# A change to a kernel

A Trainium2 kernel in Tile for eight cores. Each change is traced through the code before it is run; then its result is given, and at the end why.

## The inputs

From the reference program:

~~~python
kernel_name = 'mk_xattn_ffn_d1_seqx_r2_f4ff48'
~~~

The reference program's inputs, by name, type and shape, before any split over the cores:

~~~text
x: bfloat16 [2, 1024, 512]
ctx_768: bfloat16 [2, 2048, 384]
L0_xattn_ln1_g: bfloat16 [512]
L0_xattn_ln1_b: bfloat16 [512]
L0_xattn_ln2_g: bfloat16 [384]
L0_xattn_ln2_b: bfloat16 [384]
L0_xattn_Wq: bfloat16 [512, 512]
L0_xattn_bq: bfloat16 [512]
L0_xattn_Wk: bfloat16 [384, 512]
L0_xattn_bk: bfloat16 [512]
L0_xattn_Wv: bfloat16 [384, 512]
L0_xattn_bv: bfloat16 [512]
L0_xattn_Wo: bfloat16 [512, 512]
L0_xattn_bo: bfloat16 [512]
L0_ffn_q_node_w: bfloat16 [15, 512]
L0_ffn_q_node_b: bfloat16 [15]
L0_ffn_q_w1: bfloat16 [16, 512, 64]
L0_ffn_q_b1: bfloat16 [16, 64]
L0_ffn_q_w2: bfloat16 [16, 64, 512]
L0_ffn_q_b2: bfloat16 [16, 512]
L0_ffn_k_node_w: bfloat16 [15, 512]
L0_ffn_k_node_b: bfloat16 [15]
L0_ffn_k_w1: bfloat16 [16, 512, 64]
L0_ffn_k_b1: bfloat16 [16, 64]
L0_ffn_k_w2: bfloat16 [16, 64, 512]
L0_ffn_k_b2: bfloat16 [16, 512]
L0_ffn_v_node_w: bfloat16 [15, 512]
L0_ffn_v_node_b: bfloat16 [15]
L0_ffn_v_w1: bfloat16 [16, 512, 64]
L0_ffn_v_b1: bfloat16 [16, 64]
L0_ffn_v_w2: bfloat16 [16, 64, 512]
L0_ffn_v_b2: bfloat16 [16, 512]
~~~

## The kernel

This version passes the check below.

~~~python
import concourse.tile as tile
import concourse.bass as bass
from concourse import mybir
import numpy as np
from contextlib import ExitStack
from concourse.masks import make_identity
from concourse.kernels.custom_comms.operand import DstId, remote_transfer
from concourse.libnrt import (TRN2_NUM_CORES_PER_NODE, PhysicalAddress, get_dma_mask_from_physical,
                              logical_to_physical_core_id)
F32 = mybir.dt.float32
BF = mybir.dt.bfloat16
R = mybir.dt.float32r
H = mybir.dt.float16
AF = mybir.ActivationFunctionType
OP = mybir.AluOpType
AX = mybir.AxisListType
EPS = 1e-5
BIG = 1e30
GROUPS = [list(range(8))]
def input_shard_spec():
    return {"x": ("core_a", ("core_b", "hbm"), None), "ctx_768": ("core_a", ("core_b", "hbm"), None)}
def arm_phys(arm, rank):
    lg = arm.logical - arm.logical % 8 + rank
    lg = lg % TRN2_NUM_CORES_PER_NODE
    return logical_to_physical_core_id(lg, arm.node_id_4, trn_type="TRN2")
class Exchange:
    def __init__(self, tc, pieces):
        self.tc, self.pieces, self.held = tc, pieces, True
        self.block = tc.collective(replica_groups=GROUPS, shared_outs=[piece[0] for piece in pieces], sems=1 + len(pieces))
        self.cc = self.block.__enter__()
        self.passed = self.cc.remote_sem_update_broadcast(self.cc.sems[-1]).ins
    def send(self, which, everyone=True):
        cc = self.cc
        for arm in self.tc.SwitchCoreId([mybir.EngineType.Pool], n=4 * TRN2_NUM_CORES_PER_NODE):
            me = arm.logical % 8
            for i in which:
                out, src, targets, count = self.pieces[i]
                taken, transfers = 0, []
                for rank, dst, engines in targets(me):
                    phys = arm_phys(arm, rank)
                    free = get_dma_mask_from_physical(arm.pa.phys, phys) & ~taken
                    mask = sum([1 << e for e in range(16) if free >> e & 1][:engines])
                    assert bin(mask).count("1") == engines
                    taken |= mask
                    pa = PhysicalAddress.from_phys(phys)
                    transfers.append(remote_transfer(dst_ids=[DstId(rid=pa.rid, pnc=pa.pnc)], dma_engine_mask=mask,
                                                     remote_sem=cc.sems[i].sem, src=src, dst=dst))
                if transfers:
                    cc.remote_dma_fused(transfers)
                if not everyone and me == 0:
                    cc.wait_inc(cc.sems[i], count, acquire=[out])
        if everyone:
            for i in which:
                cc.wait_inc(cc.sems[i], self.pieces[i][3], acquire=[self.pieces[i][0]])
        if self.held:
            cc.wait_inc(cc.sems[-1], self.passed.remote_sem_inc(), acquire=[self.pieces[-1][0]])
            self.held = False
    def close(self):
        self.block.__exit__(None, None, None)
def to_mates(mine, others):
    def to(j):
        return lambda me: [(me - me % 4 + (me - j) % 4, others[j - 1], 16)]
    return [(others[j - 1], mine, to(j), 16) for j in (1, 2, 3)]
def to_first(out, src):
    return out, src, lambda me: [(0, out[:, me - 1], 8)] if me else [], 56
def routing_tree():
    tree = np.zeros((96, 96), np.float32)
    for i in range(3):
        for leaf in range(16):
            n = 0
            for lv in range(4):
                right = leaf >> (3 - lv) & 1
                tree[32 * i + n, 32 * i + leaf] = 1.0 if right else -1.0
                n = 2 * n + 1 + right
    return tree
def kernel(tc, ins, outs):
    with ExitStack() as es:
        es.enter_context(tc.manual_schedule())
        emit(tc, ins, outs, es)
def emit(tc, ins, outs, es):
    nc = tc.nc
    V, S, G, T = nc.vector, nc.scalar, nc.gpsimd, nc.tensor
    x = ins["x"]
    ctx = ins["ctx_768"]
    def W(n):
        h = ins["L0_xattn_" + n]
        return h[tuple(slice(None) for _ in h.shape)]
    def F(t, n):
        h = ins["L0_ffn_" + t + "_" + n]
        return h[tuple(slice(None) for _ in h.shape)]
    sb = es.enter_context(tc.tile_pool(name="sb", bufs=1))
    wk = es.enter_context(tc.tile_pool(name="wk", bufs=2))
    ps = es.enter_context(tc.tile_pool(name="ps", bufs=8, space=bass.MemoryType.PSUM))
    ea_cm = tc.tile_pool(name="ea", bufs=1)
    ea = ea_cm.__enter__()
    def pst(shape, dt=F32):
        return ps.tile(shape, dt, name="pb", tag="pb")
    def flat(tile3):
        return tile3[:].rearrange("p a b -> p (a b)")
    def tile_t(t):
        return slice(128 * t, 128 * t + 128)
    S.preload_act_table_set("natural_log_exp_and_others")
    rows = sb.tile([6, 512], BF, name="rows")
    V.memset(rows[:], 0.0)
    xt = sb.tile([128, 2, 512], BF, name="xt")
    cx = ea.tile([128, 4, 384], BF, name="cx")
    wqb = ea.tile([128, 4, 512], BF, name="wqb")
    wkb = ea.tile([128, 3, 512], BF, name="wkb")
    wvb = ea.tile([128, 3, 512], BF, name="wvb")
    wob = ea.tile([128, 4, 512], BF, name="wob")
    row1 = sb.tile([1, 512], BF, name="row1")
    def load_row(dst, n):
        nc.sync.dma_start(out=dst, in_=W(n).rearrange("(a d) -> a d", a=1))
    for t in range(2):
        nc.sync.dma_start(out=xt[:, t], in_=x[0][128 * t:128 * t + 128, :])
    load_row(row1[:], "ln1_g")
    nc.sync.dma_start(out=wkb[:], in_=W("Wk").rearrange("(k p) e -> p k e", p=128))
    nc.sync.dma_start(out=cx[:, 0:2], in_=ctx[0][0:256].rearrange("(t p) d -> p t d", p=128))
    nc.sync.dma_start(out=wqb[:], in_=W("Wq").rearrange("(k p) e -> p k e", p=128))
    nc.sync.dma_start(out=cx[:, 2:4], in_=ctx[0][256:512].rearrange("(t p) d -> p t d", p=128))
    for i, (n, c) in enumerate([("ln1_b", 512), ("bq", 512), ("ln2_g", 384), ("ln2_b", 384), ("bv", 512), ("bo", 512)]):
        load_row(rows[i:i + 1, 0:c], n)
    nc.sync.dma_start(out=wvb[:], in_=W("Wv").rearrange("(k p) e -> p k e", p=128))
    nc.sync.dma_start(out=wob[:], in_=W("Wo").rearrange("(k p) e -> p k e", p=128))
    idb = sb.tile([128, 128], BF, name="idb")
    make_identity(nc, idb[:])
    xho = ea.tile([128, 4, 384], H, name="xho")
    xhTo = ea.tile([128, 3, 512], H, name="xhTo")
    x1T = ea.tile([128, 2, 4, 256], BF, name="x1T")
    qT = ea.tile([128, 2, 4, 256], BF, name="qT")
    wkT = ea.tile([128, 4, 384], BF, name="wkT")
    Sc = ea.tile([128, 2, 2048], F32, name="Sc")
    uT = ea.tile([128, 2, 3, 256], H, name="uT")
    xhTm = [ea.tile([128, 3, 512], H, name="xhTm%d" % j) for j in range(3)]
    xhm = [ea.tile([128, 4, 384], H, name="xhm%d" % j) for j in range(3)]
    PT = ea.tile([128, 2, 16, 128], H, name="PT")
    Pm = ea.tile([128, 2, 2048], H, name="Pm")
    warm = sb.tile([128, 512], BF, name="warm")
    V.memset(warm[:], 0.0)
    idf = sb.tile([128, 128], F32, name="idf")
    V.tensor_copy(idf[:], idb[:])
    idh = sb.tile([128, 128], H, name="idh")
    V.tensor_copy(idh[:], idb[:])
    eps1 = sb.tile([128, 1], F32, name="eps1")
    V.memset(eps1[:], EPS * EPS)
    eps2 = sb.tile([128, 1], F32, name="eps2")
    V.memset(eps2[:], EPS)
    ones = sb.tile([1, 128], BF, name="ones")
    V.memset(ones[:], 1.0)
    nodw = sb.tile([96, 512], BF, name="nodw")
    nodb = sb.tile([1, 96], BF, name="nodb")
    b1r = sb.tile([24, 128], BF, name="b1r")
    b2m = {t: sb.tile([96, 512], BF, name="b2m" + t) for t in "qkv"}
    V.memset(nodw[:], 0.0)
    V.memset(nodb[:], 0.0)
    for t in "kvq":
        V.memset(b2m[t][:], 0.0)
    for i, t in enumerate("kvq"):
        nc.sync.dma_start(out=nodw[32 * i:32 * i + 15, :], in_=F(t, "node_w"))
        nc.sync.dma_start(out=nodb[:, 32 * i:32 * i + 15], in_=F(t, "node_b").rearrange("(a d) -> a d", a=1))
        nc.sync.dma_start(out=b1r[8 * i:8 * i + 8, :], in_=F(t, "b1").rearrange("l h -> (l h)").rearrange("(j p) -> j p", p=128))
        nc.sync.dma_start(out=b2m[t][32 * i:32 * i + 16, :], in_=F(t, "b2"))
    treef = sb.tile([96, 96], F32, name="treef")
    table = nc.inline_tensor(routing_tree())
    nc.sync.dma_start(out=treef[:], in_=table[:, :])
    w1 = {t: sb.tile([128, 4, 16, 64], BF, name="w1" + t) for t in "kvq"}
    w2 = {t: sb.tile([128, 8, 512], BF, name="w2" + t) for t in "kvq"}
    def load_w(t):
        for k in range(4):
            nc.sync.dma_start(out=w1[t][:, k], in_=F(t, "w1")[:, 128 * k:128 * k + 128, :].rearrange("l p h -> p l h"))
        nc.sync.dma_start(out=w2[t][:], in_=F(t, "w2").rearrange("l h o -> (l h) o").rearrange("(k p) o -> p k o", p=128))
    def stats(src, out_mv):
        st = wk.tile([128, 6], F32, name="st", tag="st", bufs=4)
        V.bn_stats(out=st[:], in_=src)
        V.bn_aggr(out=out_mv, in_=st[:])
    p = pst([128, 512])
    for i in range(9):
        T.matmul(p[:], warm[:, 0:128], warm[:], start=True, stop=True)
    vecb = sb.tile([128, 4, 8], BF, name="vecb")
    vecf = sb.tile([128, 4, 8], F32, name="vecf")
    g1, g2 = vecf[:, :, 0], vecf[:, :, 3]
    cmv = sb.tile([128, 4, 2], F32, name="cmv")
    crs = sb.tile([128, 4], F32, name="crs")
    cnb = sb.tile([128, 4], F32, name="cnb")
    xmv = sb.tile([128, 2, 2], F32, name="xmv")
    xr = sb.tile([128, 2], F32, name="xr")
    xn = wk.tile([128, 2, 512], F32, name="xn", tag="xn", bufs=1)
    def ctx_rstd(sl):
        S.activation(crs[:, sl], cmv[:, sl, 1], AF.Ln, bias=eps2[:])
        S.activation(crs[:, sl], crs[:, sl], AF.Exp, scale=-0.5)
    def ctx_shift(sl):
        V.scalar_tensor_tensor(cnb[:, sl], cmv[:, sl, 0], -1.0, crs[:, sl], op0=OP.mult, op1=OP.mult)
    def ctx_norm(i):
        G.tensor_scalar(xho[:, i, :], cx[:, i, :], crs[:, i:i + 1], cnb[:, i:i + 1], op0=OP.mult, op1=OP.add)
    xnb = sb.tile([128, 1], F32, name="xnb")
    for t in range(2):
        stats(xt[:, t, :], xmv[:, t, :])
    S.activation(xr[:], xmv[:, :, 1], AF.Ln, bias=eps1[:], scale=1.0 + EPS)
    S.activation(xr[:], xr[:], AF.Exp, scale=-0.5)
    V.scalar_tensor_tensor(xnb[:], xmv[:, 1, 0:1], -1.0, xr[:, 1:2], op0=OP.mult, op1=OP.mult)
    V.tensor_scalar(xn[:, 0, :], xt[:, 0, :], xmv[:, 0, 0:1], xr[:, 0:1], op0=OP.subtract, op1=OP.mult)
    S.activation(xn[:, 1, :], xt[:, 1, :], AF.Identity, scale=xr[:, 1:2], bias=xnb[:])
    for e in range(0, 4, 2):
        p = pst([128, 2, 384], BF)
        for ee in range(2):
            for k in range(3):
                T.transpose(p[:, ee, 128 * k:128 * k + 128], wkb[:, k, tile_t(e + ee)], idb[:])
        (V.tensor_copy if e == 0 else S.copy)(wkT[:, e:e + 2, :], p[:])
    pr = pst([128, 4, 16], BF)
    for k in range(4):
        T.transpose(pr[:, k, 0:1], row1[:, 128 * k:128 * k + 128], idb[0:1, 0:1])
    V.tensor_copy(vecf[:, :, 0], pr[:, :, 0])
    px = [pst([128, 2, 256]) for k in range(2)]
    px = [px[k // 2][:, k % 2] for k in range(4)]
    for t in range(2):
        for k in range(4):
            T.transpose(px[k][:, tile_t(t)], xn[:, t, tile_t(k)], idf[:])
    for K in range(4):
        S.activation(x1T[:, 0, K, :], px[K], AF.Copy, scale=g1[:, K:K + 1])
    pq = [pst([128, 256]) for e in range(4)]
    def query(h, ks):
        for k in ks:
            for e in range(4):
                T.matmul(pq[e][:], wqb[:, k, tile_t(e)], x1T[:, h, k, :], start=(h == 0 and k == 0), stop=(h == 1 and k == 3))
    query(0, (0, 1))
    for k in range(4):
        T.transpose(pr[:, k, 8:14], rows[:, 128 * k:128 * k + 128], idb[0:6, 0:6])
    query(0, (2, 3))
    def x1_lo(K):
        V.scalar_tensor_tensor(x1T[:, 1, K, :], px[K], g1[:, K:K + 1], x1T[:, 0, K, :], op0=OP.mult, op1=OP.subtract)
    cst = wk.tile([128, 4, 6], F32, name="cst", tag="cst", bufs=1)
    V.bn_stats(out=cst[:, 0], in_=cx[:, 0, :])
    V.bn_stats(out=cst[:, 1], in_=cx[:, 1, :])
    V.bn_stats(out=cst[:, 2], in_=cx[:, 2, :])
    V.bn_stats(out=cst[:, 3], in_=cx[:, 3, :])
    for i in range(4):
        V.bn_aggr(out=cmv[:, i, :], in_=cst[:, i])
    V.tensor_copy(vecf[:, :, 1:7], pr[:, :, 8:14])
    V.tensor_copy(vecb[:, :, 1:7], pr[:, :, 8:14])
    x1_lo(0)
    ctx_rstd(slice(0, 4))
    bqv = sb.tile([128, 4], F32, name="bqv")
    pbq = pst([128, 4])
    for e in range(4):
        for k in range(4):
            T.matmul(pbq[:, e:e + 1], wqb[:, k, tile_t(e)], vecb[:, k, 1:2], start=(k == 0), stop=(k == 3))
    x1_lo(1)
    ctx_shift(slice(0, 4))
    ctx_norm(1)
    for i in (0, 3):
        S.activation(xho[:, i, :], cx[:, i, :], AF.Identity, scale=crs[:, i:i + 1], bias=cnb[:, i:i + 1])
    x1_lo(2)
    x1_lo(3)
    V.tensor_scalar(xho[:, 2, :], cx[:, 2, :], crs[:, 2:3], cnb[:, 2:3], op0=OP.mult, op1=OP.add)
    V.tensor_tensor(bqv[:], pbq[:], vecf[:, :, 2], op=OP.add)
    query(1, (0, 1, 2))
    for d in range(3):
        p = pst([128, 4, 128], H)
        for i in range(4):
            T.transpose(p[:, i, :], xho[:, i, 128 * d:128 * d + 128], idh[:])
        V.tensor_copy(xhTo[:, d, :], p[:].rearrange("p a b -> p (a b)"))
        if d == 1:
            query(1, (3,))
    for e in range(4):
        S.activation(qT[:, 0, e, :], pq[e][:], AF.Identity, bias=bqv[:, e:e + 1])
    ex = Exchange(tc, to_mates(flat(xhTo), [flat(m) for m in xhTm]) + to_mates(flat(xho), [flat(m) for m in xhm]))
    ex.send(range(6))
    ex.close()
    xhT, xh = [xhTo] + xhTm, [xho] + xhm
    for e in range(4):
        V.scalar_tensor_tensor(qT[:, 1, e, :], pq[e][:], bqv[:, e:e + 1], qT[:, 0, e, :], op0=OP.add, op1=OP.subtract)
    tvp = sb.tile([128, 4, 2], BF, name="tvp")
    tv = sb.tile([128, 4], F32, name="tv")
    pv = pst([128, 4])
    for e in range(4):
        for k in range(3):
            T.matmul(pv[:, e:e + 1], wvb[:, k, tile_t(e)], vecb[:, k, 4:5], start=(k == 0), stop=(k == 2))
    V.tensor_tensor(tv[:], pv[:], vecf[:, :, 5], op=OP.add)
    V.tensor_copy(tvp[:, :, 0], tv[:])
    V.tensor_tensor(tvp[:, :, 1], tv[:], tvp[:, :, 0], op=OP.subtract)
    pu = [pst([128, 256]) for d in range(3)]
    for h, order in enumerate(([(d, e) for e in range(4) for d in range(3)], [(d, e) for d in range(3) for e in range(4)])):
        for d, e in order:
            T.matmul(pu[d][:], wkT[:, e, tile_t(d)], qT[:, h, e, :], start=(h == 0 and e == 0), stop=(h == 1 and e == 3))
    for d in range(3):
        S.activation(uT[:, 0, d, :], pu[d][:], AF.Copy, scale=g2[:, d:d + 1])
        V.scalar_tensor_tensor(uT[:, 1, d, :], pu[d][:], g2[:, d:d + 1], uT[:, 0, d, :], op0=OP.mult, op1=OP.subtract)
    for t in "kvq":
        V.memset(w1[t][0:1, 0, 0, 0:1], 0.0)
        load_w(t)
    SC1 = 512 ** -0.5
    rl = sb.tile([128, 2], F32, name="rl")
    nms = {}
    x1 = sb.tile([128, 2, 512], F32, name="x1")
    xc = sb.tile([128, 2, 512], F32, name="xc")
    def cross(t, between):
        mx = wk.tile([128, 4], F32, name="mx", tag="mx")
        for c in range(4):
            p = pst([128, 512])
            for h in range(2):
                for d in range(3):
                    T.matmul(p[:], uT[:, h, d, tile_t(t)], xhT[c][:, d, :],
                             start=(h == 0 and d == 0), stop=(h == 1 and d == 2))
            V.tensor_scalar(Sc[:, t, 512 * c:512 * c + 512], p[:], SC1, None, op0=OP.mult, op1=OP.max,
                            accum_out=mx[:, c:c + 1])
            between(c)
        nm = wk.tile([128, 1], F32, name="nm", tag="nm")
        V.tensor_reduce(nm[:], mx[:], axis=AX.X, op=OP.max, negate=True)
        nms[t] = nm
    lsum = sb.tile([128, 2, 2], F32, name="lsum")
    def soft(t):
        for h in range(2):
            S.activation(Pm[:, t, 1024 * h:1024 * h + 1024], Sc[:, t, 1024 * h:1024 * h + 1024], AF.Exp,
                         bias=nms[t][:], accum_out=lsum[:, t, h:h + 1])
    def row_scale(t):
        ls = wk.tile([128, 1], F32, name="ls", tag="ls")
        V.tensor_tensor(ls[:], lsum[:, t, 0:1], lsum[:, t, 1:2], op=OP.add)
        V.reciprocal(rl[:, t:t + 1], ls[:])
    def flip(t, h):
        p = pst([128, 8, 128], H)
        for i in range(8):
            T.transpose(p[:, i, :], Pm[:, t, 1024 * h + 128 * i:1024 * h + 128 * i + 128], idh[:])
        V.tensor_copy(PT[:, t, 8 * h:8 * h + 8, :], p[:])
    po, oTs, x1p = {}, {}, {}
    def pv_half(t, h, ds=range(3)):
        if h == 0:
            po[t] = pst([128, 3, 128])
        elif 0 in ds:
            oTs[t] = wk.tile([128, 2, 3, 128], BF, name="oT", tag="oT")
        for d in ds:
            for i in range(8 * h, 8 * h + 8):
                T.matmul(po[t][:, d, :], xh[i // 4][:, i % 4, tile_t(d)], PT[:, t, i, :],
                         start=(d == 0 and i == 0), stop=(d == 2 and i == 15))
    def pair(t):
        for d in range(3):
            S.activation(oTs[t][:, 0, d], po[t][:, d], AF.Copy, scale=g2[:, d:d + 1])
        for d in range(3):
            V.scalar_tensor_tensor(oTs[t][:, 1, d], po[t][:, d], g2[:, d:d + 1], oTs[t][:, 0, d], op0=OP.mult, op1=OP.subtract)
    pvT, vTs = {}, {}
    def value(t):
        pvT[t] = [pst([128, 2, 128]) for i in range(2)]
        vTs[t] = wk.tile([128, 2, 4, 128], BF, name="vT", tag="vT")
        for i in range(2):
            for ee in range(2):
                e = 2 * i + ee
                for h in range(2):
                    for d in range(3):
                        T.matmul(pvT[t][i][:, ee, :], wvb[:, d, tile_t(e)], oTs[t][:, h, d, :], start=(ee == 0 and h == 0 and d == 0),
                                 stop=(ee == 1 and h == 1 and d == 2))
            S.copy(vTs[t][:, 0, 2 * i:2 * i + 2], pvT[t][i][:])
            if t == 0:
                value_lo(t, i)
    def value_lo(t, i):
        e = slice(2 * i, 2 * i + 2)
        V.tensor_tensor(vTs[t][:, 1, e], pvT[t][i][:], vTs[t][:, 0, e], op=OP.subtract)
    def project(t, halves):
        if halves[0] == 0:
            x1p[t] = pst([128, 512])
        for h in halves:
            for e in range(4):
                T.matmul(x1p[t][:], vTs[t][:, h, e, :], wob[:, e, :], start=(h == 0 and e == 0), stop=(h == 1 and e == 3))
    zh = sb.tile([128, 2, 512], H, name="zh")
    zl = sb.tile([128, 2, 512], H, name="zl")
    zT = sb.tile([128, 2, 4, 256], H, name="zT")
    selT = sb.tile([96, 256], H, name="selT")
    zst = {}
    def residual(t):
        V.scalar_tensor_tensor(x1[:, t, :], x1p[t][:], rl[:, t:t + 1], xc[:, t, :], op0=OP.mult, op1=OP.add)
        mv = wk.tile([128, 2], F32, name="mv", tag="mv")
        stats(x1[:, t, :], mv[:])
        zr = wk.tile([128, 1], F32, name="zr", tag="zr")
        S.activation(zr[:], mv[:, 1:2], AF.Ln, bias=eps2[:])
        S.activation(zr[:], zr[:], AF.Exp, scale=-0.5)
        zst[t] = (mv, zr)
    def znorm(t):
        mv, zr = zst[t]
        zf = wk.tile([128, 512], F32, name="zf", tag="zf")
        nmr = wk.tile([128, 1], F32, name="nmr", tag="nmr")
        V.tensor_scalar(zh[:, t, :], x1[:, t, :], mv[:, 0:1], zr[:], op0=OP.subtract, op1=OP.mult)
        V.scalar_tensor_tensor(nmr[:], mv[:, 0:1], -1.0, zr[:], op0=OP.mult, op1=OP.mult)
        S.activation(zf[:], x1[:, t, :], AF.Identity, scale=zr[:], bias=nmr[:])
        zst[t] = zf
    def znorm_lo(t):
        V.tensor_tensor(zl[:, t, :], zst[t][:], zh[:, t, :], op=OP.subtract)
    def zflip(t, h):
        zz = (zh, zl)[h]
        p = pst([128, 4, 128], H)
        for k in range(4):
            T.transpose(p[:, k, :], zz[:, t, 128 * k:128 * k + 128], idh[:])
        (S.copy if h == 1 else V.tensor_copy)(zT[:, h, :, tile_t(t)], p[:])
    rt = {}
    def route_a(t):
        pr = pst([96, 128])
        for h in range(2):
            for k in range(4):
                T.matmul(pr[:], nwT[:, k, :], zT[:, h, k, tile_t(t)], start=(h == 0 and k == 0), stop=(h == 1 and k == 3))
        bits = wk.tile([96, 128], BF, name="bits", tag="bits")
        V.tensor_scalar(bits[:], pr[:], nb[:], 0.5, op0=OP.is_ge, op1=OP.subtract)
        rt[t] = bits
    def route_b(t):
        pl = pst([96, 128])
        T.matmul(pl[:], tree[:], rt[t][:], start=True, stop=True)
        V.tensor_scalar(selT[:, tile_t(t)], pl[:], 1.75, None, op0=OP.is_ge)
    nwT = sb.tile([128, 4, 96], BF, name="nwT")
    nb = sb.tile([96, 1], F32, name="nb")
    pf = {}
    def const_row():
        pc = pst([128, 512])
        for c in range(4):
            for h in range(2):
                T.matmul(pc[:, tile_t(c)], pcp[:, h, c:c + 1].to_broadcast([128, 128]), idb[:],
                         start=(c == 0 and h == 0), stop=(c == 3 and h == 1))
        for t in range(2):
            V.tensor_tensor(xc[:, t, :], pc[:], xt[:, t, :], op=OP.add)
    b1c = sb.tile([128, 24], F32, name="b1c")
    def nodes():
        pn = pst([128, 4, 128], BF)
        for k in range(4):
            T.transpose(pn[:, k, 0:96], nodw[:, 128 * k:128 * k + 128], idb[0:96, 0:96])
        pb = pst([128, 32], BF)
        T.transpose(pb[:, 0:24], b1r[:], idb[0:24, 0:24])
        pc = pst([96, 1])
        T.matmul(pc[:], nodb[:], ones[:, 0:1], start=True, stop=True)
        return pn, pb, pc
    def nodes_out(pn, pb, pc):
        V.tensor_copy(nwT[:], pn[:, :, 0:96])
        V.tensor_copy(b1c[:], pb[:, 0:24])
        V.tensor_scalar(nb[:], pc[:], -1.0, None, op0=OP.mult)
    pcv = sb.tile([128, 4], F32, name="pcv")
    pcp = sb.tile([128, 2, 4], BF, name="pcp")
    def between0(c):
        if c:
            return
        pv = pst([128, 4, 2])
        for c in range(4):
            for e in range(4):
                T.matmul(pv[:, c, :], wob[:, e, tile_t(c)], tvp[:, e, :], start=(c == 0 and e == 0), stop=(c == 3 and e == 3))
        V.tensor_tensor(pcv[:], pv[:, :, 0], vecf[:, :, 6], op=OP.add)
        V.tensor_tensor(pcv[:], pv[:, :, 1], pcv[:], op=OP.add)
        V.tensor_copy(pcp[:, 0], pcv[:])
        V.tensor_tensor(pcp[:, 1], pcv[:], pcp[:, 0], op=OP.subtract)
    def between1(c):
        if c == 0:
            const_row()
        elif c in (1, 2):
            flip(0, c - 1)
    cross(0, between0)
    soft(0)
    tree = sb.tile([96, 96], BF, name="tree")
    G.tensor_copy(tree[:], treef[:])
    cross(1, between1)
    soft(1)
    row_scale(0)
    pv_half(0, 0)
    pv_half(0, 1, (0, 1))
    flip(1, 0)
    pv_half(0, 1, (2,))
    flip(1, 1)
    pair(0)
    pv_half(1, 0)
    value(0)
    pv_half(1, 1)
    pair(1)
    project(0, (0, 1))
    value(1)
    residual(0)
    pn = nodes()
    value_lo(1, 0)
    value_lo(1, 1)
    znorm(0)
    project(1, (0,))
    zflip(0, 0)
    nodes_out(*pn)
    znorm_lo(0)
    project(1, (1,))
    row_scale(1)
    def up(ty, t, half):
        p = pst([128, 4, 128])
        for jj in range(4):
            for k in range(4):
                T.matmul(p[:, jj, :], w1[ty][:, k, 8 * half + 2 * jj:8 * half + 2 * jj + 2, :].rearrange("p a b -> p (a b)"),
                         zT[:, 0, k, tile_t(t)], start=(jj == 0 and k == 0), stop=(jj == 3 and k == 3))
        return p
    k0 = up("k", 0, 0)
    zflip(0, 1)
    residual(1)
    ea_cm.__exit__(None, None, None)
    la = es.enter_context(tc.tile_pool(name="la", bufs=1, reuse_waits="tile"))
    hTs = {t: la.tile([128, 8, 256], H, name="hT" + t) for t in "kvq"}
    kT = la.tile([128, 4, 256], H, name="kT")
    vv = la.tile([128, 2, 512], H, name="vv")
    q2 = la.tile([128, 4, 256], H, name="q2")
    kTm = [la.tile([128, 4, 256], H, name="kTm%d" % j) for j in range(3)]
    vm = [la.tile([128, 2, 512], H, name="vm%d" % j) for j in range(3)]
    parts = [(t, slice(256 * c, 256 * c + 256)) for t in range(2) for c in range(2)]
    ob_all = [la.tile([128, 7, 256], BF, name="oball%d" % i) for i in range(4)]
    ob = [la.tile([128, 256], BF, name="ob%d" % i) for i in range(4)]
    msk = [la.tile([128, 3, 8, 128], H, name="msk%d" % t) for t in range(2)]
    scr = es.enter_context(tc.tile_pool(name="dr", bufs=1, space=bass.MemoryType.DRAM))
    leaves = [scr.tile([2, 48, 128], H, name="leaves%d" % t) for t in range(2)]
    def spread(t):
        nc.sync.dma_start(out=leaves[t][:].rearrange("l r n -> r l n"), in_=selT[:, tile_t(t)])
        for nets in (slice(0, 1), slice(1, 3)):
            for l in range(2):
                src = leaves[t][l].rearrange("(i j) n -> i j n", i=3)[nets, 0:8].unsqueeze(0)
                nc.sync.dma_start(out=msk[t][64 * l:64 * l + 64, nets],
                                  in_=src.to_broadcast([64, nets.stop - nets.start, 8, 128]))
    def hidden(ty, t, half, p):
        i = 8 * "kvq".index(ty) + 4 * half
        if half == 0:
            for jj in range(4):
                S.activation(hTs[ty][:, jj, tile_t(t)], p[:, jj, :], AF.Relu, bias=b1c[:, i + jj:i + jj + 1])
        else:
            V.tensor_tensor(hTs[ty][:, 4:8, tile_t(t)], p[:], b1c[:, i:i + 4].unsqueeze(2).to_broadcast([128, 4, 128]), op=OP.add)
    def gate(ty, t):
        i = "kvq".index(ty)
        h = hTs[ty][:, 0:4, tile_t(t)]
        V.tensor_tensor(h, h, msk[t][:, i, 0:4], op=OP.mult)
        h = hTs[ty][:, 4:8, tile_t(t)]
        V.scalar_tensor_tensor(h, h, 0.0, msk[t][:, i, 4:8], op0=OP.max, op1=OP.mult)
    def out_t(ty, dst, t):
        p = pst([128, 4, 128])
        for o in range(4):
            T.matmul(p[:, o, :], b2m[ty][:, tile_t(o)], selT[:, tile_t(t)], start=True, stop=False)
            for j in range(8):
                T.matmul(p[:, o, :], w2[ty][:, j, tile_t(o)], hTs[ty][:, j, tile_t(t)], start=False, stop=(j == 7))
        if t == 0 or ty == "q":
            S.copy(dst[:, :, tile_t(t)], p[:])
        else:
            V.tensor_copy(dst[:, :, tile_t(t)], p[:])
    def out_v(t):
        p = pst([128, 512])
        T.matmul(p[:], selT[:, tile_t(t)], b2m["v"][:], start=True, stop=False)
        for j in range(8):
            T.matmul(p[:], hTs["v"][:, j, tile_t(t)], w2["v"][:, j, :], start=False, stop=(j == 7))
        if t == 0:
            S.copy(vv[:, t, :], p[:])
        else:
            V.tensor_copy(vv[:, t, :], p[:])
    def ups(ty, t):
        for half in range(2):
            hidden(ty, t, half, up(ty, t, half))
    k1 = up("k", 0, 1)
    route_a(0)
    hidden("k", 0, 0, k0)
    znorm(1)
    hidden("k", 0, 1, k1)
    v0 = up("v", 0, 0)
    route_b(0)
    spread(0)
    hidden("v", 0, 0, v0)
    znorm_lo(1)
    hidden("v", 0, 1, up("v", 0, 1))
    zflip(1, 0)
    ups("q", 0)
    zflip(1, 1)
    hidden("k", 1, 0, up("k", 1, 0))
    k1 = up("k", 1, 1)
    route_a(1)
    hidden("k", 1, 1, k1)
    hidden("v", 1, 0, up("v", 1, 0))
    route_b(1)
    spread(1)
    gate("k", 0)
    hidden("v", 1, 1, up("v", 1, 1))
    gate("v", 0)
    out_t("k", kT, 0)
    out_v(0)
    gate("q", 0)
    gate("k", 1)
    ups("q", 1)
    out_t("k", kT, 1)
    ex = Exchange(tc, to_mates(flat(kT), [flat(m) for m in kTm]) + to_mates(flat(vv), [flat(m) for m in vm])
                  + [to_first(ob_all[i][:], ob[i][:]) for i in range(4)])
    ex.send(range(3))
    gate("v", 1)
    out_t("q", q2, 0)
    out_v(1)
    ex.send(range(3, 6))
    gate("q", 1)
    ks, vs = [kT] + kTm, [vv] + vm
    P2 = [la.tile([128, 1024], H, name="P2%d" % t) for t in range(2)]
    PT2 = [la.tile([128, 8, 128], H, name="PT2%d" % t) for t in range(2)]
    ls2 = sb.tile([128, 2, 2], F32, name="ls2")
    r2 = sb.tile([128, 2], F32, name="r2")
    def scores(t):
        mx = wk.tile([128, 2], F32, name="mx2", tag="mx2")
        pp = []
        for c in range(2):
            p = pst([128, 2, 256])
            for r in range(2):
                for d in range(4):
                    T.matmul(p[:, r, :], q2[:, d, tile_t(t)], ks[2 * c + r][:, d, :], start=(d == 0), stop=(d == 3))
            V.tensor_reduce(mx[:, c:c + 1], p[:].rearrange("p a b -> p (a b)"), axis=AX.X, op=OP.max)
            pp.append(p)
        nm = wk.tile([128, 1], F32, name="nm2", tag="nm2")
        V.tensor_scalar(nm[:], mx[:, 0:1], mx[:, 1:2], -SC1, op0=OP.max, op1=OP.mult)
        for c in range(2):
            S.activation(P2[t][:, 512 * c:512 * c + 512], pp[c][:].rearrange("p a b -> p (a b)"), AF.Exp, bias=nm[:],
                         scale=SC1, accum_out=ls2[:, t, c:c + 1])
    def flip2(t, c):
        p = pst([128, 4, 128], H)
        for i in range(4):
            T.transpose(p[:, i, :], P2[t][:, 512 * c + 128 * i:512 * c + 128 * i + 128], idh[:])
        V.tensor_copy(PT2[t][:, 4 * c:4 * c + 4, :], p[:])
    def norm2(t):
        V.tensor_tensor(r2[:, t:t + 1], ls2[:, t, 0:1], ls2[:, t, 1:2], op=OP.add)
        V.reciprocal(r2[:, t:t + 1], r2[:, t:t + 1])
    def mix(i):
        t, cols = parts[i]
        p = pst([128, 256])
        for c in range(8):
            T.matmul(p[:], PT2[t][:, c, :], vs[c // 2][:, c % 2, cols], start=(c == 0), stop=(c == 7))
        V.scalar_tensor_tensor(ob[i][:], p[:], r2[:, t:t + 1], x1[:, t, cols], op0=OP.mult, op1=OP.add)
    scores(0)
    out_t("q", q2, 1)
    flip2(0, 0)
    flip2(0, 1)
    norm2(0)
    scores(1)
    mix(0)
    mix(1)
    flip2(1, 0)
    flip2(1, 1)
    norm2(1)
    mix(2)
    mix(3)
    for i in range(4):
        ex.send((6 + i,), everyone=False)
    ex.close()
    rank = nc.sync.partition_id()
    rows_out = outs[0][:, :, :].rearrange("b (r t p) d -> t p (b r) d", t=2, p=128)
    with tc.If(rank == 0):
        for i, (t, cols) in enumerate(parts):
            nc.sync.dma_start(out=rows_out[t][:, 0, cols], in_=ob[i][:])
            nc.sync.dma_start(out=rows_out[t][:, 1:8, cols], in_=ob_all[i][:])
~~~

## The check

Each version is built for the chip and then run in the instruction-level simulator with its race detector on. The run must end, and the outputs must be finite and agree with the reference within bounds. A version can fail by a data race, a semaphore race, a deadlock, NaN or inf, wrong values, a read of memory that it has not written, or a refusal by the build. The simulator fills memory that was never written with NaN and refuses most reads of bytes that still belong to an earlier tile. Tile gives a tile its slot at its first write; tiles of one tag take their slots in the order in which the code first writes them, while other ready work may be reordered; a deadlock over slots is found when the kernel is built.

## Change 1, to the kernel above

~~~diff
--- before.py
+++ after.py
@@ -115,9 +115,9 @@
         nc.sync.dma_start(out=xt[:, t], in_=x[0][128 * t:128 * t + 128, :])
     load_row(row1[:], "ln1_g")
     nc.sync.dma_start(out=wkb[:], in_=W("Wk").rearrange("(k p) e -> p k e", p=128))
-    nc.sync.dma_start(out=cx[:, 0:2], in_=ctx[0][0:256].rearrange("(t p) d -> p t d", p=128))
-    nc.sync.dma_start(out=wqb[:], in_=W("Wq").rearrange("(k p) e -> p k e", p=128))
-    nc.sync.dma_start(out=cx[:, 2:4], in_=ctx[0][256:512].rearrange("(t p) d -> p t d", p=128))
+    for h in range(2):
+        nc.sync.dma_start(out=wqb[:, 2 * h:2 * h + 2], in_=W("Wq")[256 * h:256 * h + 256, :].rearrange("(k p) e -> p k e", p=128))
+        nc.sync.dma_start(out=cx[:, 2 * h:2 * h + 2], in_=ctx[0][256 * h:256 * h + 256].rearrange("(t p) d -> p t d", p=128))
     for i, (n, c) in enumerate([("ln1_b", 512), ("bq", 512), ("ln2_g", 384), ("ln2_b", 384), ("bv", 512), ("bo", 512)]):
         load_row(rows[i:i + 1, 0:c], n)
     nc.sync.dma_start(out=wvb[:], in_=W("Wv").rearrange("(k p) e -> p k e", p=128))
@@ -174,7 +174,7 @@
         V.bn_stats(out=st[:], in_=src)
         V.bn_aggr(out=out_mv, in_=st[:])
     p = pst([128, 512])
-    for i in range(9):
+    for i in range(8):
         T.matmul(p[:], warm[:, 0:128], warm[:], start=True, stop=True)
     vecb = sb.tile([128, 4, 8], BF, name="vecb")
     vecf = sb.tile([128, 4, 8], F32, name="vecf")
@@ -192,29 +192,37 @@
         V.scalar_tensor_tensor(cnb[:, sl], cmv[:, sl, 0], -1.0, crs[:, sl], op0=OP.mult, op1=OP.mult)
     def ctx_norm(i):
         G.tensor_scalar(xho[:, i, :], cx[:, i, :], crs[:, i:i + 1], cnb[:, i:i + 1], op0=OP.mult, op1=OP.add)
-    xnb = sb.tile([128, 1], F32, name="xnb")
-    for t in range(2):
+    def x_stats(t):
         stats(xt[:, t, :], xmv[:, t, :])
-    S.activation(xr[:], xmv[:, :, 1], AF.Ln, bias=eps1[:], scale=1.0 + EPS)
-    S.activation(xr[:], xr[:], AF.Exp, scale=-0.5)
-    V.scalar_tensor_tensor(xnb[:], xmv[:, 1, 0:1], -1.0, xr[:, 1:2], op0=OP.mult, op1=OP.mult)
-    V.tensor_scalar(xn[:, 0, :], xt[:, 0, :], xmv[:, 0, 0:1], xr[:, 0:1], op0=OP.subtract, op1=OP.mult)
-    S.activation(xn[:, 1, :], xt[:, 1, :], AF.Identity, scale=xr[:, 1:2], bias=xnb[:])
-    for e in range(0, 4, 2):
+        S.activation(xr[:, t:t + 1], xmv[:, t, 1:2], AF.Ln, bias=eps1[:], scale=1.0 + EPS)
+        S.activation(xr[:, t:t + 1], xr[:, t:t + 1], AF.Exp, scale=-0.5)
+    def x_norm(t):
+        V.tensor_scalar(xn[:, t, :], xt[:, t, :], xmv[:, t, 0:1], xr[:, t:t + 1], op0=OP.subtract, op1=OP.mult)
+    def wk_flip(e):
         p = pst([128, 2, 384], BF)
         for ee in range(2):
             for k in range(3):
                 T.transpose(p[:, ee, 128 * k:128 * k + 128], wkb[:, k, tile_t(e + ee)], idb[:])
-        (V.tensor_copy if e == 0 else S.copy)(wkT[:, e:e + 2, :], p[:])
+        return p
+    def x_flip(t):
+        for k in range(4):
+            T.transpose(px[k][:, tile_t(t)], xn[:, t, tile_t(k)], idf[:])
     pr = pst([128, 4, 16], BF)
+    px = [pst([128, 2, 256]) for k in range(2)]
+    px = [px[k // 2][:, k % 2] for k in range(4)]
     for k in range(4):
         T.transpose(pr[:, k, 0:1], row1[:, 128 * k:128 * k + 128], idb[0:1, 0:1])
+    x_stats(0)
+    x_stats(1)
+    x_norm(0)
     V.tensor_copy(vecf[:, :, 0], pr[:, :, 0])
-    px = [pst([128, 2, 256]) for k in range(2)]
-    px = [px[k // 2][:, k % 2] for k in range(4)]
-    for t in range(2):
-        for k in range(4):
-            T.transpose(px[k][:, tile_t(t)], xn[:, t, tile_t(k)], idf[:])
+    x_norm(1)
+    pw0 = wk_flip(0)
+    x_flip(0)
+    pw1 = wk_flip(2)
+    x_flip(1)
+    V.tensor_copy(wkT[:, 0:2, :], pw0[:])
+    S.copy(wkT[:, 2:4, :], pw1[:])
     for K in range(4):
         S.activation(x1T[:, 0, K, :], px[K], AF.Copy, scale=g1[:, K:K + 1])
     pq = [pst([128, 256]) for e in range(4)]
@@ -222,45 +230,41 @@
         for k in ks:
             for e in range(4):
                 T.matmul(pq[e][:], wqb[:, k, tile_t(e)], x1T[:, h, k, :], start=(h == 0 and k == 0), stop=(h == 1 and k == 3))
-    query(0, (0, 1))
+    def x1_lo(K):
+        V.scalar_tensor_tensor(x1T[:, 1, K, :], px[K], g1[:, K:K + 1], x1T[:, 0, K, :], op0=OP.mult, op1=OP.subtract)
+    query(0, range(4))
     for k in range(4):
         T.transpose(pr[:, k, 8:14], rows[:, 128 * k:128 * k + 128], idb[0:6, 0:6])
-    query(0, (2, 3))
-    def x1_lo(K):
-        V.scalar_tensor_tensor(x1T[:, 1, K, :], px[K], g1[:, K:K + 1], x1T[:, 0, K, :], op0=OP.mult, op1=OP.subtract)
+    query(1, (0, 1, 2))
     cst = wk.tile([128, 4, 6], F32, name="cst", tag="cst", bufs=1)
-    V.bn_stats(out=cst[:, 0], in_=cx[:, 0, :])
-    V.bn_stats(out=cst[:, 1], in_=cx[:, 1, :])
-    V.bn_stats(out=cst[:, 2], in_=cx[:, 2, :])
-    V.bn_stats(out=cst[:, 3], in_=cx[:, 3, :])
+    for i in range(4):
+        if i >= 2:
+            x1_lo(i - 2)
+        V.bn_stats(out=cst[:, i], in_=cx[:, i, :])
     for i in range(4):
         V.bn_aggr(out=cmv[:, i, :], in_=cst[:, i])
+    ctx_rstd(slice(0, 4))
+    x1_lo(2)
+    ctx_shift(slice(0, 4))
+    ctx_norm(1)
+    S.activation(xho[:, 0, :], cx[:, 0, :], AF.Identity, scale=crs[:, 0:1], bias=cnb[:, 0:1])
     V.tensor_copy(vecf[:, :, 1:7], pr[:, :, 8:14])
     V.tensor_copy(vecb[:, :, 1:7], pr[:, :, 8:14])
-    x1_lo(0)
-    ctx_rstd(slice(0, 4))
+    x1_lo(3)
+    for i in (2, 3):
+        V.tensor_scalar(xho[:, i, :], cx[:, i, :], crs[:, i:i + 1], cnb[:, i:i + 1], op0=OP.mult, op1=OP.add)
     bqv = sb.tile([128, 4], F32, name="bqv")
     pbq = pst([128, 4])
     for e in range(4):
         for k in range(4):
             T.matmul(pbq[:, e:e + 1], wqb[:, k, tile_t(e)], vecb[:, k, 1:2], start=(k == 0), stop=(k == 3))
-    x1_lo(1)
-    ctx_shift(slice(0, 4))
-    ctx_norm(1)
-    for i in (0, 3):
-        S.activation(xho[:, i, :], cx[:, i, :], AF.Identity, scale=crs[:, i:i + 1], bias=cnb[:, i:i + 1])
-    x1_lo(2)
-    x1_lo(3)
-    V.tensor_scalar(xho[:, 2, :], cx[:, 2, :], crs[:, 2:3], cnb[:, 2:3], op0=OP.mult, op1=OP.add)
     V.tensor_tensor(bqv[:], pbq[:], vecf[:, :, 2], op=OP.add)
-    query(1, (0, 1, 2))
+    query(1, (3,))
     for d in range(3):
         p = pst([128, 4, 128], H)
         for i in range(4):
             T.transpose(p[:, i, :], xho[:, i, 128 * d:128 * d + 128], idh[:])
         V.tensor_copy(xhTo[:, d, :], p[:].rearrange("p a b -> p (a b)"))
-        if d == 1:
-            query(1, (3,))
     for e in range(4):
         S.activation(qT[:, 0, e, :], pq[e][:], AF.Identity, bias=bqv[:, e:e + 1])
     ex = Exchange(tc, to_mates(flat(xhTo), [flat(m) for m in xhTm]) + to_mates(flat(xho), [flat(m) for m in xhm]))
~~~

### Trace

1. The hunks in the diff's order.
 - Loads: `wqb` now arrives as two halves, interleaved with the two `cx` halves. Buffers `wqb`, `cx`.
 - Warm-up: nine matmuls become eight, into one `pb` tile.
 - Normalisation of x: `x_stats(t)` and `x_norm(t)` replace the joint code. `xnb` is gone. `wk_flip` returns its PSUM tile, `x_flip` writes `px`, and `pr` and `px` are created earlier. Buffers `xmv`, `xr`, `xn`, `wkT`, `vecf`, tag `pb`.
 - Query and context: `query(0, range(4))` comes first, then the `pr` transposes, then `query(1, (0, 1, 2))`. The `bn_stats` loop now carries `x1_lo(0)` and `x1_lo(1)`. `x1_lo(2)`, `x1_lo(3)`, the `xho` rows and `bqv` move. `query(1, (3,))` leaves the `d` loop. Buffers `x1T`, `pq`, `pbq`, `cst`, `cmv`, `crs`, `cnb`, `xho`.

2. Loads. For h=0, `wqb[:, 0:2]` receives rows 0 to 255 of Wq, and "(k p) e -> p k e" gives k of 2. For h=1, `wqb[:, 2:4]` receives rows 256 to 511. The `cx` slices are 0:2 and 2:4 with the same row ranges. All four k and all four context tiles are covered, and the shapes [128, 2, 512] and [128, 2, 384] match.

3. Warm-up. Each matmul has `start=True, stop=True` and nothing reads the tile, so eight or nine gives the same data.

4. Does any surviving line read `xnb`? Its only uses were the removed `scalar_tensor_tensor` and the removed Identity activation. The new `x_norm(1)` is a `V.tensor_scalar` with subtract then mult on `xmv[:, 1, 0:1]` and `xr[:, 1:2]`. Both are [128, 1] fp32 scalars, which VectorE accepts. `x_stats(0)` and `x_stats(1)` write `xmv` and `xr` before `x_norm(0)` and `x_norm(1)` read them. `eps1` was set by the earlier memset. `x_flip(0)` reads `xn[:, 0]` after `x_norm(0)`, and `x_flip(1)` reads `xn[:, 1]` after `x_norm(1)`.

5. Is `px` named before `x_flip` runs? `x_flip` is defined earlier, but it is first called after both `px` assignments, so the name resolves.

6. Slots of tag `pb`, eight banks. First writes in code order are: warm tile 1, `pr` 2 (the `row1` transposes), `pw0` 3, the two `px` tiles 4 and 5 (`x_flip(0)`), `pw1` 6, `pq` 7 to 10, `pbq` 11, and the three `xhTo` tiles 12 to 14.
 Can `pq[2]` and `pq[3]` get a bank? The warm tile has no reader and is finished. `pw0` and `pw1` are emptied by `V.tensor_copy(wkT[:, 0:2, :], pw0[:])` and `S.copy(wkT[:, 2:4, :], pw1[:])`, both ahead of the queries.
 Live at that point are `pr`, two `px` and four `pq`, seven banks, and `pbq` makes eight. Allocation from a pool of free slots therefore has a place for each. A strict rotation would give tile 10 the bank of `pr`, which is still awaited by transposes later on the same TensorE queue. The documented allocator draws from free slots, so that cycle is not assumed.
 Tiles 12 to 14 need `pr`, `px` or `pbq` back. Their last readers (`vecb` copy, `x1_lo(3)`, the `bqv` add) are all issued earlier.

7. Accumulation in `pq`. Each `pq[e]` is a [128, 256] fp32 tile in its own bank. `start` is true only at h=0, k=0, and `stop` only at h=1, k=3. The sequence h=0 k=0..3, h=1 k=0..2, then h=1 k=3 keeps one group per bank. The Trainium skill's PSUM page states that a matmul without the first flag adds where the written bit is set, so the eight partial products sum. The flags are sound.

8. The operands of those matmuls. `query` reads `x1T[:, h, k, :]`. For h=0 the four writes are `S.activation(x1T[:, 0, K, :], px[K], ...)`, issued before `query(0, range(4))`.
 For h=1, who writes `x1T[:, 1, k, :]`? The only writer is `x1_lo(K)`: `V.scalar_tensor_tensor(x1T[:, 1, K, :], px[K], ...)`.
 Its calls by hand: the new loop has i=0 and i=1 with no call, i=2 with `x1_lo(0)`, i=3 with `x1_lo(1)`. Then `x1_lo(2)` follows `ctx_rstd`, and `x1_lo(3)` follows the `vecb` copy.
 Now the reads: `query(1, (0, 1, 2))` stands directly after the `pr` transposes and before `cst = wk.tile(...)`, hence before the loop. Moving the `def x1_lo` above it does not call it.

9. Could dependency tracking still put `x1_lo(0)` first? Tile derives RAW, WAR and WAW edges from the access history as instructions are traced. When the k=0 matmul of h=1 is traced, no write to `x1T[:, 1, 0, :]` exists, so no RAW edge can arise. When `x1_lo(0)` is traced later, the earlier matmul read makes a WAR edge, and VectorE must then wait for TensorE. The order is therefore fixed the wrong way: the read certainly precedes the write.
 In the version before, `x1_lo(0)` to `x1_lo(3)` all preceded `query(1, (0, 1, 2))`; this ordering was lost in the move.

10. What is in those bytes? `x1T` is in pool `ea` with `bufs=1`, and its slot was given at the h=0 write. The h=1 half, 4 x 256 bf16 or 2 KiB per partition, has no earlier writer in the kernel: no memset, no DMA. The matmul with k=0, e=0 streams [128, 256] of never-written SBUF, which the simulator holds as NaN. k=1 and k=2 do the same. `query(1, (3,))` comes after `x1_lo(3)` and is fine.

11. Remaining places. `ctx_rstd` follows all four `bn_aggr`, `ctx_shift` follows `crs`, and `xho` tiles 0, 1, 2, 3 are written by ScalarE, GpSimd and twice VectorE before the `d` loop transposes them. `pbq` reads `vecb[:, k, 1:2]` after its copy from `pr`. GpSimd touches only SBUF in `ctx_norm(1)`. Nothing further breaks here.

12. Weighing. The slot order of step 6 holds under free-slot allocation. The read of step 10 is certain on every schedule, because the traced order makes the write wait for the read. NaN in `pq`, then `qT`, would be its consequence, but the unwritten read is met first. The forecast is a failure by reading `x1T[:, 1, 0:3, :]` before it is written.

Verdict before the run: it reads memory that it has not written, or goes out of bounds (chance of passing: 3 in 100).

### Result

The version read memory that it had not written, or went out of bounds.

~~~text
concourse.bass_interp.WorkerFailure: Worker process crashed during simulation: 1 (exit code 1), 2 (exit code 1), 3 (exit code 1), 4 (exit code 1), 5 (exit code 1), 6 (exit code 1), 7 (exit code 1), 8 (exit code 1)
Worker 1 raised RuntimeError: Attempt to read data for sbuf tensor x1T_141 (id: 17) accessed memory that's uninitialized
(The other workers' errors are in this exception's `raised`, and on stderr.)
~~~

## Trying a fix

Steps 8 to 10 found this fault: the tensor `x1T_141` that all eight workers' run stops on is `x1T`, read at h=1 by `query(1, (0, 1, 2))`. A repair must put that call behind `x1_lo(0)`, `x1_lo(1)` and `x1_lo(2)`; directly after the last is the earliest place.

~~~diff
--- before.py
+++ after.py
@@ -236,5 +236,4 @@
     for k in range(4):
         T.transpose(pr[:, k, 8:14], rows[:, 128 * k:128 * k + 128], idb[0:6, 0:6])
-    query(1, (0, 1, 2))
     cst = wk.tile([128, 4, 6], F32, name="cst", tag="cst", bufs=1)
     for i in range(4):
@@ -246,4 +245,5 @@
     ctx_rstd(slice(0, 4))
     x1_lo(2)
+    query(1, (0, 1, 2))
     ctx_shift(slice(0, 4))
     ctx_norm(1)
~~~

All three slices of the h=1 half are then written before the matmuls that read them, and `query(1, (3,))` already follows `x1_lo(3)`. The call creates no tile and still precedes `pbq`, so the count of eight banks is unchanged. What remains is a fault hidden behind the first, such as rounding from the new `x_norm(1)` that tips a routing decision. It looks unlikely. Chance of passing: 90 in 100.

The patched version passed the check.

The run confirms that the unwritten read is gone and that the eight banks and the rounding of `x_norm(1)` hold in the simulator; the patched version was not run on a chip. The patch cures the fault. TensorE keeps its order, the `pr` transposes, `query(1, (0, 1, 2))`, then `pbq`, and the rest of the change is kept. The try's "all eight workers' run stops on" is unsupported: the printed tensor is worker 1's.

## Why change 1 failed

Tile takes dependencies from the traced order of reads and writes, so in straight-line code (no run-time loop around the two) a write traced after a read of the same bytes waits for it and does not supply it. That rests on how Tile tracks accesses; that unwritten bytes may as a rule not be read comes from the stated check. Before the change, all four `x1_lo` calls stood ahead of the h=1 matmuls. A chip would be harmed too: leftover SBUF bytes would be multiplied into `pq`, giving wrong queries (not run).

The trace in hindsight. The forecast was right, by the true cause. Steps 8 to 10 decided it, and they hold: the only writer of the h=1 half, its four calls by hand, and no earlier write of that half. Step 6 rested on the builder's slot choice, which the printed lines do not show; its bank count stands as printed. The patched version keeps the same order of first writes for `pr`, `px`, `pq` and `pbq`, and it built and ran, so that doubt is settled for the simulator's build.

To carry over. When a Tile change moves a consumer such as `query(1, ...)` across the calls of a helper, list the calls that write the bytes it reads and check that each call whose values it needs stands before the read in traced order (`x1_lo(3)` may stay behind `query(1, (0, 1, 2))`, which does not read its slice); moving the helper's `def` orders nothing.
